# A change to a kernel

A Trainium2 kernel in raw Bass. Each change is traced through the code before it is run; then its result is given, and at the end why.

## The inputs

From the reference program:

~~~python
kernel_name = 'mk_vit_tower_d1_tok_img512_r4_0ab9c4'
~~~

The reference program's inputs, by name, type and shape:

~~~text
x: float32 [128, 3, 224, 224]
L0_tok_W: float32 [128, 2352]
L0_tok_b: float32 [128]
L0_tok_class_token: float32 [1, 128]
L0_tok_pos_embed: float32 [65, 128]
L0_attn_W_c: float32 [256, 128]
L0_ffn_ln_in_g: float32 [128]
L0_ffn_ln_in_b: float32 [128]
L0_ffn_router_w: float32 [128, 16]
L0_ffn_router_b: float32 [16]
L0_ffn_ew1: float32 [16, 128, 512]
L0_ffn_eb1: float32 [16, 512]
L0_ffn_ew2: float32 [16, 512, 128]
L0_ffn_eb2: float32 [16, 128]
L0_ffn_sw1: float32 [128, 256]
L0_ffn_sb1: float32 [256]
L0_ffn_sw2: float32 [256, 128]
L0_ffn_sb2: float32 [128]
L0_ffn_ff_ln_g: float32 [128]
L0_ffn_ff_ln_b: float32 [128]
L0_ffn_ff_w1: float32 [128, 512]
L0_ffn_ff_b1: float32 [512]
L0_ffn_ff_w2: float32 [512, 128]
L0_ffn_ff_b2: float32 [128]
~~~

## The kernel

This version passes the check below. Parts that the changes do not touch are left out, as marked.

~~~python
from contextlib import ExitStack
import numpy as np
import concourse.bass as bass
from concourse import mybir
F32 = mybir.dt.float32
F32R = mybir.dt.float32r
BF16 = mybir.dt.bfloat16
U32 = mybir.dt.uint32
I32 = mybir.dt.int32
ALU = mybir.AluOpType
ACT = mybir.ActivationFunctionType
AX = mybir.AxisListType
P = 128
D = 128
BATCH, CH, IMG, PATCH = 128, 3, 224, 28
NP = IMG // PATCH
SEQ = NP * NP
KROWS = CH * PATCH
PATCH_TILES = BATCH * SEQ // P
TILES = PATCH_TILES + 1
GT = 4
GTOK = GT * P
GIMG = GTOK // SEQ
GROUPS = PATCH_TILES // GT
TOKENS = TILES * P
E, DH, DS = 16, 512, 256
EC, SC = DH // P, DS // P
TOPK = 2
TEMP = 0.7
SHARED = 0.25
EPS = 1e-5
EROWS = 256
EH = EROWS // P
CAP = -(-TOKENS // EROWS) * EROWS + EROWS
EXPERT_TILES = (TOKENS * TOPK + E * (EROWS - 1)) // EROWS
SPARE_TILES = EXPERT_TILES - TOKENS * TOPK // EROWS
ZROWS = E * CAP + SPARE_TILES * EROWS
MAIN = 21
BLOCKS = ((0, 32), (32, 64), (64, KROWS))
EXTRA = PATCH - MAIN
W_TILES = -(-MAIN // 4)
FOURTH = 96
DVE_GAPS = [(0, 0), (0, 2), (0, 4), (1, 4), (1, 6), (1, 0), (1, 2)]
POOL_GAPS = [(0, 1), (0, 3), (0, 5), (0, 6), (0, 7), (1, 3), (1, 5), (1, 7), (1, 1)]
assert MAIN == len(BLOCKS) * EXTRA and MAIN % 4 == 1
QUADS = MAIN // 4
UNITS = QUADS + 1
HALVES = 2
HTOK, HIMG = GTOK // HALVES, GIMG // HALVES
N_LOADS = 18
EARLY = 7
SH_ORDER = list(range(GROUPS + 1))
C_ID, C_MASK, C_CLS, C_KEEP, C_IOTA, C_PREF, C_BASE, C_TILE = 0, 128, 192, 193, 194, 210, 338, 354
C_TOK, C_NONE = C_TILE + 1, C_TILE + 1 + TILES
C_CAP = C_NONE + 2
C_END = C_CAP + 2 * EH
ZW = D + 2
# ... lines 58 to 62 left out
V_LG, V_LB, V_FG, V_FB, V_TB = V_FB2 + 1, V_FB2 + 2, V_FB2 + 3, V_FB2 + 4, V_FB2 + 5
V_END = V_TB + 1
# ... lines 65 to 81 left out
def build(nc, consts, x, tok_w, tok_b, cls_tok, pos, w_c, ln_g, ln_b, r_w, r_b, ew1, eb1, ew2, eb2,
          sw1, sb1, sw2, sb2, f_g, f_b, fw1, fb1, fw2, fb2, out):
    with ExitStack() as ctx:
        def sb(name, shape, dt=F32):
            return ctx.enter_context(nc.sbuf_tensor(name, shape, dt))
        def sem(name):
            return ctx.enter_context(nc.semaphore(name))
        def dram(name, shape, dt=F32):
            return nc.dram_tensor(name, shape, dt, kind="Internal").ap()
# ... lines 91 to 115 left out
        XCOLS = GIMG * NP * IMG
        XZ = XCOLS // 4
# ... lines 118 to 122 left out
        carved = [0]
        def carve(n):
            carved[0] += n
            assert carved[0] <= 2 * XCOLS
            return region[:, carved[0] - n:carved[0]]
        W = EC * P
# ... lines 129 to 139 left out
        yout = [carve(EH * D).rearrange("p (h d) -> p h d", h=EH) for _ in range(2)]
        fw1_t = carve(DH)
        fw2_t = carve(EC * D).rearrange("p (c d) -> p c d", c=EC)
        r_res = carve(TILES * D)
        sh_res = carve(TILES * D)
        carved[0] = shared_with_stage3
        moe = carve(GT * D).rearrange("p (t d) -> p t d", t=GT)
        z4 = carve(GT * D).rearrange("p (t d) -> p t d", t=GT)
        h4T = carve(GTOK)
        ffs = carve(EC * GTOK).rearrange("p (c r) -> p c r", c=EC)
        assert carved[0] <= eh_at
        carved[0] = eh_at
        gat = [carve(GT * TOPK * D).rearrange("p (t k d) -> p t k d", t=GT, k=TOPK) for _ in range(2)]
# ... lines 153 to 166 left out
        def tm(name):
            return sb(name, [P, GT, D])
# ... lines 169 to 183 left out
        st = sb("st", [P, GT, 6])
        mv = sb("mv", [P, GT, 2])
        var1 = sb("var1", [P, GT])
        rstd1 = sb("rstd1", [P, GT])
        var2 = sb("var2", [P, 2 * GT])
        rstd2 = sb("rstd2", [P, 2 * GT])
        rs1 = sb("rs1", [P, GT])
        rs2 = sb("rs2", [P, GT])
        mx = sb("mx", [P, GT])
        sm = sb("sm", [P, GT])
        rsm = sb("rsm", [P, GT])
        st2 = sb("st2", [P, GT, 6])
        mv2 = sb("mv2", [P, GT, 2])
        gsm = sb("gsm", [P, GT])
# ... lines 198 to 204 left out
        m2 = sb("m2", [P, GT, E], BF16)
# ... lines 206 to 212 left out
        nt = sb("nt", [P, E])
# ... lines 214 to 225 left out
        bank = [ctx.enter_context(nc.psum_tensor(f"bank{i}", [P, 512], F32)) for i in range(8)]
        def tiles_of(b, w=D):
            return bank[b][:, 0:GT * w].rearrange("p (t d) -> p t d", t=GT)
# ... lines 229 to 231 left out
        SHU_BANK, SHD_BANK = (1, 6), (0, 2)
# ... lines 233 to 271 left out
        shu_done, shu_used, shr_ready = sem("shu_done"), sem("shu_used"), sem("shr_ready")
        gat_loaded = [sem(f"gat_loaded{u}") for u in range(2)]
        fw_parts, h4l_ready, mix0_done = sem("fw_parts"), sem("h4l_ready"), sem("mix0_done")
        hth_ready, htl_ready = sem("hth_ready"), sem("htl_ready")
        u_done, u_used = sem("u_done"), sem("u_used")
        shd_done, mix_done = sem("shd_done"), sem("mix_done")
        var4_ready, rstd4_ready, z4_ready, tz_done, h4T_ready = (
            sem("var4_ready"), sem("rstd4_ready"), sem("z4_ready"), sem("tz_done"), sem("h4T_ready"))
        ffd_done, res_ready, out_ready, out_stored = (
            sem("ffd_done"), sem("res_ready"), sem("out_ready"), sem("out_stored"))
        wait_carried = sem("wait_carried")
        dve_step3 = sem("dve_step3")
        A_STEPS, R_STEPS = 7, 16
        FF_BANK = (0, 1, 2, 3)
        FFD_BANK = (4, 7)
        DVE_STEPS, DVE_STEPS3 = A_STEPS + R_STEPS, 2
        def bc(ap, shape):
            return ap.to_broadcast(shape)
        def groups(eng, first, last, body):
            assert (last - first) % 2 == 0
            with eng.Fori(0, (last - first) // 2) as i:
                for j in range(first, first + 2):
                    body(i * 2 + j, j % 2, i + j // 2)
        def one(body, g):
            body(g, g % 2, g // 2)
        def plain(eng):
            eng.sem_inc(wait_carried, 1)
        def sh_tiles(i):
            return GT if SH_ORDER[i] < GROUPS else 1
        def col(n):
            return cols[:, n:n + 1]
        def half(k, u):
            return xb[k].rearrange("p (u t x) -> p u t x", u=HALVES, x=PATCH)[:, u]
        def block_parts(k, u, n):
            lo, hi = BLOCKS[n]
            buf = half(k, u)
            hi = lo + P - FOURTH
            return buf[FOURTH:P, :, n * EXTRA:(n + 1) * EXTRA], buf[lo:hi, :, MAIN:PATCH]
        def zero_gap(eng, g, b, done):
            w = XCOLS // GIMG
            eng.memset(xb[g][2 * 32:FOURTH, b * w:(b + 1) * w], 0.0).then_inc(done, 1)
        def units_before(g, u):
            return g * (HALVES * UNITS) + u * UNITS
        def zero_tails(eng, first):
            eng.wait_ge(tail_ready, 1)
            with eng.Fori(0, E // 8) as e:
                rows = [eng.value_load(tail[0:1, bass.ds(e * 4 + (first + n), 1)], min_val=0, max_val=ZROWS - EROWS)
                        for n in range(4)]
                for row in rows:
                    eng.dma_start(z_rows[bass.ds(row, EROWS)].rearrange("(p h) d -> p h d", p=P), zsrc)\
                       .then_inc(tails_zeroed, 16)
        block = ctx.enter_context(nc.Block())
        @block.sync
        def _(sp):
            def load_x(g, k, u):
                for b in range(u * HIMG, (u + 1) * HIMG):
                    if isinstance(g, int) and g < 2:
                        for eng_zeroed, order in ((gap_zeroed_dve, DVE_GAPS), (gap_zeroed_pool, POOL_GAPS)):
                            if (g, b) in order:
                                sp.wait_ge(eng_zeroed, order.index((g, b)) + 1)
                    dst = xb[k][0:KROWS].rearrange("p (b n w) -> p b n w", b=GIMG, n=NP)[:, b]
                    for c in range(CH):
                        src = x[bass.ds(g * GIMG + b, 1), c].rearrange("o (n y) w -> y (o n) w", y=PATCH)
                        sp.dma_start(dst[c:KROWS:CH], src).then_inc(x_loaded[k][u], 16)
            def reload_x(g, k, u):
                sp.wait_ge(xact_ready, units_before(g - 2, u + 1))
                load_x(g, k, u)
            def stores(r, k, h, nt=GT):
                tile = r * GT - GT if nt == GT else PATCH_TILES
                sp.wait_ge(hT_ready, r + 1)
                sp.dma_start(ht_dram[:, bass.ds(tile, nt)],
                             hT[:, 0:nt * P].rearrange("p (t c) -> p t c", t=nt)).then_inc(hT_free, 16)
                sp.wait_ge(r_ready, r + 1)
                sp.dma_start(r_dram[:, bass.ds(tile, nt)], rr[:, 0:nt]).then_inc(r_free, 16)
# ... lines 346 to 355 left out
            def step(g, k, h, nt=GT):
                reload_x(g + 2, k, 0)
                stores(g - 1, 1 - k, h - 1 + k, nt)
                reload_x(g + 2, k, 1)
# ... lines 360 to 364 left out
            def load_ht(i):
                q, nt = SH_ORDER[i], sh_tiles(i)
                sp.wait_ge(hT_free, 16 * (q + 2) if nt == GT else 16)
                if i >= 2:
                    sp.wait_ge(htl_ready, i - 1)
                sp.dma_start(ht3[i % 2][:, 0:nt * P].rearrange("p (t c) -> p t c", t=nt),
                             ht_dram[:, q * GT:q * GT + nt]).then_inc(ht_loaded[i % 2], 16)
# ... lines 372 to 387 left out
            def expert_weights(j, n):
                ex = sp.value_load(ejc[0:1, bass.ds(j, 1)], min_val=0, max_val=E - 1)
                sp.wait_ge(w1l_ready, j - 3) if n >= 4 else None
                sp.dma_start(w1b[n % 4], ew1[bass.ds(ex, 1)].rearrange("o d h -> d (o h)")).then_inc(w1_loaded[n % 4], 16)
                sp.wait_ge(down_done, j - 3) if n >= 4 else None
                sp.dma_start(w2b[n % 4], ew2[bass.ds(ex, 1)].rearrange("o (c p) d -> p (o c) d", p=P))\
                  .then_inc(w2_loaded[n % 4], 16)
            def first_row(j):
                return sp.value_load(rowj[0:1, bass.ds(j, 1)], min_val=0, max_val=ZROWS - EROWS)
            def expert_rows(j, n, row=None):
                row = first_row(j) if row is None else row
                sp.wait_ge(dstf_ready, j - 3) if n >= 4 else None
                sp.dma_start(zin[n % 4], z_rows[bass.ds(row, EROWS)].rearrange("(p h) d -> p h d", p=P))\
                  .then_inc(zin_loaded[n % 4], 16)
            def expert_loads(j, n):
                expert_rows(j, n)
                expert_weights(j, n)
# ... lines 405 to 433 left out
            def store_out(q, nt=GT):
                sp.wait_ge(out_ready, q + 2)
                res = r_res.rearrange("p (t d) -> p t d", d=D)
                for t in range(nt):
                    if nt == GT:
                        dst = out[bass.ds(q * GIMG + 2 * t, 2), 1:SEQ + 1]
                    else:
                        dst = out[:, 0]
                    sp.dma_start(dst, res[:, bass.ds(q * GT + t, 1)].rearrange("p o d -> p (o d)"))\
                      .then_inc(out_stored, 16)
            def load_gat(q, k, nt=GT):
                if not (isinstance(q, int) and q < 2):
                    sp.wait_ge(mix_done, q - 1)
                src = y_tok[0:TOPK * TOKENS].rearrange("(p t k) d -> p t (k d)", p=P, k=TOPK)
                sp.dma_start(gat[k][:, 0:nt].rearrange("p t k d -> p t (k d)"), src[:, bass.ds(q * GT, nt)])\
                  .then_inc(gat_loaded[k], 16)
            def step3(q, k, h):
                load_gat(q + 4, k)
                store_out(q)
# ... lines 453 to 469 left out
        def _(act):
# ... lines 471 to 513 left out
            def take_patch(g):
                act.wait_ge(xunit_used, units_before(g, HALVES))
                act.activation(hF[:, :], pa[:, :], ACT.Identity, bias=col(V_TB)).then_inc(hF_ready, 1)
            def take_x(g):
                act.wait_ge(t2_done, g + 1)
                act.activation(xT, t2[:, :], ACT.Copy)
                act.activation(xs[:, :, 0:SEQ - 1], t2[:, :].rearrange("p (i s) -> p i s", s=SEQ)[:, :, 0:SEQ - 1],
                               ACT.Copy).then_inc(xT_ready, 1)
            def take_z(g, k, h, nt=GT):
                if not (isinstance(g, int) and g == 0):
                    act.wait_ge(hT_free, g * 16)
                act.wait_ge(t5_done, g + 1)
                act.activation(hT[:, 0:nt * P], t5[:, 0:nt * P], ACT.Identity, scale=col(V_LG), bias=col(V_LB))\
                   .then_inc(hT_ready, 1)
            def take_r(g, k, h, nt=GT):
                if not (isinstance(g, int) and g == 0):
                    act.wait_ge(r_free, g * 16)
                act.wait_ge(rs_ready, g + 1)
                for t in range(nt):
                    ins = act.activation(rr[:, t], h2[:, t], ACT.Identity, scale=rs1[:, t:t + 1], bias=rs2[:, t:t + 1])
                ins.then_inc(r_ready, 1)
            def take_s(g):
                act.wait_ge(smax_ready, g + 1)
                act.activation(s_t[:, :, :], s_t[:, :, :], ACT.Exp).then_inc(e_ready, 1)
            def route_b(g, nt=GT):
                act.wait_ge(gate_ready, g + 1)
                act.activation(d18[:, 0:nt], d18[:, 0:nt], ACT.Exp, scale=1.0 / TEMP).then_inc(gexp_ready, 1)
            def take_a(g):
                act.wait_ge(t3_done, g + 1)
                act.activation(aT[:, :], t3[:, :], ACT.Copy).then_inc(aT_ready, 1)
            def take_c(g):
                act.wait_ge(c_done, g + 1)
                act.activation(cT[:, :], c_ps[:, :], ACT.Copy).then_inc(cT_ready, 1)
            def take_w(g, nt=GT):
                act.wait_ge(w_done, g + 1)
                act.activation(th[:, 0:nt * P], w_ps[:, 0:nt * P], ACT.Tanh, scale=0.5).then_inc(th_ready, 1)
            def ht_high(i):
                w = sh_tiles(i) * P
                act.wait_ge(ht_loaded[i % 2], i // 2 * 16 + 16)
                if i >= 2:
                    act.wait_ge(shu_done, SC * (i - 1))
                act.activation(hth[i % 2][:, 0:w], ht3[i % 2][:, 0:w], ACT.Copy).then_inc(hth_ready, 1)
            def sh_silu(i):
                w = sh_tiles(i) * P
                for c in range(SC):
                    act.wait_ge(shu_done, SC * i + c + 1)
                    if i >= 2:
                        act.wait_ge(shd_done, i - 1)
                    act.activation(shs[i % 2][:, c, 0:w], bank[SHU_BANK[c]][:, 0:w], ACT.Silu, bias=col(V_SB1 + c))\
                       .then_inc(shu_used, 1)
            def shared(i):
                sh_silu(i)
                ht_high(i + 2)
            def exp_table():
                act.activation(spare[:, :], neghalf[:, 0:1], ACT.Exp)
            def body(g, k, h, ahead=2, nt=GT, fill=False):
                def high(lo, hi):
                    if ahead:
                        copy_units(g + 1, 1 - k, lo, hi)
                def high_next(lo, hi):
                    if ahead > 1:
                        copy_units(g + 2, k, lo, hi)
# ... lines 576 to 624 left out
            def take_in(j, n):
                act.wait_ge(h2l_ready, j - 1) if n > 1 else None
                act.wait_ge(tin_done, j + 1)
                act.activation(h2T[n % 2], bank[0][:, 0:EROWS], ACT.Identity, scale=col(V_LG), bias=col(V_LB))\
                   .then_inc(h2T_ready, 1)
            def silus(j, n, ahead=True):
                ex = act.value_load(ejc[0:1, bass.ds(j, 1)], min_val=0, max_val=E - 1)
                bias = [cols[:, bass.ds(ex * EC + c, 1)] for c in range(EC)]
                for c in range(EC):
                    if c == 2 and ahead:
                        take_in(j + 1, n + 1)
                    act.wait_ge(up_done, j * EC + c + 1)
                    act.activation(ehT[n % 2][:, c], bank[1 + c][:, 0:EROWS], ACT.Silu, bias=bias[c])\
                       .then_inc(eh_ready, 1)
# ... lines 639 to 649 left out
            for j in range(EXPERT_TILES - 4, EXPERT_TILES):
                silus(j, j, ahead=j + 1 < EXPERT_TILES)
            def silu3(n, b, dst, bias, w):
                act.wait_ge(u_done, n + 1)
                act.activation(dst[:, 0:w], bank[b][:, 0:w], ACT.Silu, bias=bias).then_inc(u_used, 1)
            def z_in(q, nt=GT):
                act.wait_ge(tz_done, q + 1)
                act.activation(h4T[:, 0:nt * P], bank[5][:, 0:nt * P], ACT.Identity, scale=col(V_FG), bias=col(V_FB))
                act.activation(h4h[:, 0:nt * P], bank[5][:, 0:nt * P], ACT.Identity, scale=col(V_FG), bias=col(V_FB))\
                   .then_inc(h4T_ready, 1)
            def ff_silu(q, n, nt=GT):
                for c in range(EC):
                    silu3(n + c, FF_BANK[c], ffs[:, c], col(V_FB1 + c), nt * P)
            ht_high(EARLY)
            ht_high(EARLY + 1)
            for i in range(EARLY, EARLY + 3):
                shared(i)
            z_in(0)
            for i in range(EARLY + 3, GROUPS - 1):
                shared(i)
            sh_silu(GROUPS - 1)
            sh_silu(GROUPS)
            def step3(q, k, h, z1=GT, now=GT):
                ff_silu(q, q * EC, now)
                if z1:
                    z_in(q + 1, z1)
            groups(act, 0, GROUPS - 2, step3)
            one(step3, GROUPS - 2)
            step3(GROUPS - 1, 1, GROUPS // 2 - 1, z1=1)
            step3(GROUPS, 0, GROUPS // 2, z1=0, now=1)
        @block.gpsimd
        def _(pool):
            pool.memset(neghalf[:, :], -0.5).then_inc(neghalf_set, 1)
            pool.wait_ge(neghalf_set, 1)
            for n in range(8):
                zero_gap(pool, *POOL_GAPS[n], gap_zeroed_pool)
            pool.wait_ge(wp_t, W_TILES)
            zero_gap(pool, *POOL_GAPS[8], gap_zeroed_pool)
            pool.wait_ge(gap_zeroed_pool, len(POOL_GAPS))
            def rstd(var_ready, n, dst, var, ready):
                pool.wait_ge(var_ready, n)
                pool.tensor_tensor(dst, var, neghalf[:, 0:var.shape[1]], ALU.pow).then_inc(ready, 1)
            pool.wait_ge(memset_done, 1)
            for u in range(2):
                at = E * CAP + u * EROWS
                pool.dma_start(z_rows[at:at + EROWS].rearrange("(p h) d -> p h d", p=P), zsrc).then_inc(z_free[u], 16)
            rstd(cls_var, 1, rstd1[:, 0:1], var1[:, 0:1], cls_rstd)
            def scatter(r, k, nt=GT):
                pool.wait_ge(z_ready, r + 1)
                pool.wait_ge(pos_ready, r + 1)
                plain(pool)
                for t in range(nt):
                    for s in range(TOPK):
                        n = t * TOPK + s
                        pool.indirect_dma_start(z_rows, bass.IndirectOffsetOnAxis(posg[k][:, n:n + 1], 0),
                                                z[k][:, t], None).then_inc(z_free[k], 16)
            def norms(g):
                rstd(var1_ready, g + 1, rstd1[:, :], var1[:, :], rstd1_ready)
                rstd(var2_ready, g + 1, rstd2[:, :], var2[:, :], rstd2_ready)
            def step(g, k, h):
                norms(g)
                scatter(g - 1, 1 - k)
            norms(0)
            norms(1)
            scatter(0, 0, 1)
            groups(pool, 2, GROUPS, step)
            rstd(var2_ready, GROUPS + 1, rstd2[:, :], var2[:, :], rstd2_ready)
            scatter(GROUPS - 1, 1)
            scatter(GROUPS, 0)
            def store_y(j, n):
                pool.wait_ge(yout_ready, j + 1)
                plain(pool)
                for i in range(EH):
                    pool.indirect_dma_start(y_tok, bass.IndirectOffsetOnAxis(dsti[n % 2][:, i:i + 1], 0),
                                            yout[n % 2][:, i], None).then_inc(y_free[n % 2], 16)
            store_y(0, 0)
            store_y(1, 1)
            with pool.Fori(1, EXPERT_TILES // 2) as i:
                for n in range(2):
                    store_y(i * 2 + n, n)
            def norms3(q, nt=GT):
                rstd(var4_ready, q + 1, rstd1[:, :], var1[:, :], rstd4_ready)
                res = r_res[:, bass.ds(q * GTOK, nt * D)].rearrange("p (t d) -> p t d", t=nt)
                pool.tensor_tensor(res, res, moe[:, 0:nt], ALU.add).then_inc(res_ready, 1)
            for q in range(2):
                norms3(q)
            with pool.Fori(2, GROUPS) as q:
                norms3(q)
            norms3(GROUPS, 1)
        @block.vector
        def _(dve):
            def move_block(g, k, h, u, n):
                if n == 0:
                    dve.wait_ge(x_loaded[k][u], h * (16 * HIMG * CH) + 16 * HIMG * CH)
                dst, src = block_parts(k, u, n)
                dve.tensor_copy(dst, src).then_inc(block_moved, 1)
# ... lines 746 to 779 left out
            def link(ins):
                n[0] += 1
                ins.then_inc(dve_setup, 1)
            def settle():
                dve.wait_ge(dve_setup, n[0])
# ... lines 785 to 791 left out
            settle()
            dve.tensor_scalar(var1[:, 0:1], mv[:, 0, 1:2], EPS, None, ALU.add).then_inc(cls_var, 1)
            dve.wait_ge(cls_rstd, 1)
            dve.tensor_scalar(xcls, hcls[:, :], mv[:, 0, 0:1], rstd1[:, 0:1], ALU.subtract, ALU.mult)\
# ... lines 796 to 799 left out
            settle()
            def stats(src, nt, st, mv, link, settle):
                for t in range(nt):
                    ins = dve.bn_stats(st[:, t], src(t))
                settle(link(ins))
                plain(dve)
                for t in range(nt):
                    ins = dve.bn_aggr(mv[:, t], st[:, t])
                settle(link(ins))
            def normalise(dst, src, mv, scale, nt):
                for t in range(nt):
                    ins = dve.tensor_scalar(dst[:, t, 0:D], src[:, t], mv[:, t, 0:1], scale[:, t:t + 1],
                                            ALU.subtract, ALU.mult)
                return ins
            mask3 = bc(mask.unsqueeze(1), [P, GT, SEQ])
            def attend_norm(g, k, link, settle):
                dve.wait_ge(h_ready, g + 1)
                stats(lambda t: h[k][:, t], GT, st, mv, link, settle)
                dve.tensor_scalar(var1[:, :], mv[:, :, 1], EPS, None, ALU.add).then_inc(var1_ready, 1)
            def shared_weights():
                dve.wait_ge(sh_loaded, 48)
                dve.tensor_copy(sw1h, sw1_t).then_inc(sw_high, 1)
                dve.tensor_scalar(sw2_t, sw2_t, SHARED, None, ALU.mult).then_inc(sw_parts, 1)
                dve.tensor_scalar(sbq[:, :], sbq[:, :], SHARED, None, ALU.mult).then_inc(sw_parts, 1)
                dve.wait_ge(sw_high, 1)
                dve.tensor_tensor(sw1l, sw1_t, sw1h, ALU.subtract).then_inc(sw_parts, 1)
            def ht_low(i):
                w = sh_tiles(i) * P
                dve.wait_ge(hth_ready, i + 1)
                dve.tensor_tensor(htl[i % 2][:, 0:w], ht3[i % 2][:, 0:w], hth[i % 2][:, 0:w], ALU.subtract).then_inc(htl_ready, 1)
            def sh_rows(i):
                q, nt = SH_ORDER[i], sh_tiles(i)
                dve.wait_ge(shd_done, i + 1)
                if i == 0:
                    dve.wait_ge(sw_parts, 3)
                dve.tensor_tensor(sh_res[:, q * GTOK:q * GTOK + nt * D].rearrange("p (t d) -> p t d", t=nt),
                                  tiles_of(SHD_BANK[i % 2])[:, 0:nt], bc(sbq[:, :].unsqueeze(1), [P, nt, D]), ALU.add)\
                   .then_inc(shr_ready, 1)
            def body(r, k, h_, nt=GT, attn=True, ahead=2, fill=False):
                m = [0]
                nk = nt * TOPK
                slot = r * nk - nk if nt == GT else PATCH_TILES * TOPK
                tile = r * GT - GT if nt == GT else PATCH_TILES
                def link(ins):
                    m[0] += 1
                    ins.then_inc(dve_step, 1)
                    return m[0]
                def settle(n):
                    dve.wait_ge(dve_step, r * DVE_STEPS + n)
                def move(n):
                    if ahead:
                        move_block(r + 1, 1 - k, h_ + k, 1, n)
                def move_next(n):
                    if ahead > 1:
                        move_block(r + 2, k, h_ + 1, 0, n)
# ... lines 855 to 980 left out
            def tlink(ins):
                n[0] += 1
                ins.then_inc(tab_step, 1)
                dve.wait_ge(tab_step, n[0])
# ... lines 985 to 996 left out
            dve.scalar_tensor_tensor(out=ejt[:, 1:2], in0=ejt[:, 0:1], scalar=float(CAP), in1=tj[:, :], op0=ALU.mult,
                                     op1=ALU.add).then_inc(ejt_ready, 1)
            dve.wait_ge(tej_done, 1)
            tlink(dve.tensor_scalar(ejc[:, :], bank[6][0:1, 0:EXPERT_TILES], float(E - 1), None, ALU.min))
# ... lines 1001 to 1004 left out
            dve.wait_ge(tab_ready, 1)
            def rows_out(j, n, h_):
                ex = dve.value_load(ejc[0:1, bass.ds(j, 1)], min_val=0, max_val=E - 1)
                bias = eb2_rows[:, bass.ds(ex * D, D)]
                if n > 1:
                    dve.wait_ge(y_free[n % 2], h_ * (16 * EH))
                dve.wait_ge(dstf_ready, j + 1)
                dve.tensor_tensor(dsti[n % 2][:, :], dstf[:, bass.ds(j * EH, EH)],
                                  cst[:, C_CAP + n % 2 * EH:C_CAP + (n % 2 + 1) * EH], ALU.min)
                dve.wait_ge(down_done, j + 1)
                dve.tensor_tensor(yout[n % 2], bank[5 + n % 2][:, 0:EROWS].rearrange("p (h d) -> p h d", h=EH),
                                  bc(bias.unsqueeze(1), [P, EH, D]), ALU.add).then_inc(yout_ready, 1)
            def split_w1(j, n, h):
                dve.wait_ge(up_done, j * EC - EC) if n > 1 else None
                dve.wait_ge(w1_loaded[n % 4], h * 16 + 16)
                dve.tensor_copy(w1h[n % 2], w1b[n % 4]).then_inc(w1h_ready, 1)
                dve.wait_ge(w1h_ready, j + 1)
                dve.tensor_tensor(w1l[n % 2], w1b[n % 4], w1h[n % 2], ALU.subtract).then_inc(w1l_ready, 1)
            def split_rows(j, n):
                dve.wait_ge(up_done, j * EC - EC) if n > 1 else None
                dve.wait_ge(h2T_ready, j + 1)
                dve.tensor_copy(h2h[n % 2], h2T[n % 2]).then_inc(h2h_ready, 1)
                dve.scalar_tensor_tensor(out=dstf[:, bass.ds(j * EH, EH)].unsqueeze(2), in0=zin[n % 4][:, :, D + 1:ZW],
                                         scalar=ejb[:, bass.ds(j, 1)], in1=zin[n % 4][:, :, D:D + 1],
                                         op0=ALU.is_equal, op1=ALU.add).then_inc(dstf_ready, 1)
                dve.wait_ge(h2h_ready, j + 1)
                dve.tensor_tensor(h2l[n % 2], h2T[n % 2], h2h[n % 2], ALU.subtract).then_inc(h2l_ready, 1)
            def step2(j, n, q=0):
                static = isinstance(j, int)
                if not static or j + 1 < EXPERT_TILES:
                    split_rows(j + 1, n + 1)
                if not static or j + 2 < EXPERT_TILES:
                    split_w1(j + 2, n + 2, q + (n + 2) // 4)
                if n >= 1 and not (static and j > EXPERT_TILES):
                    rows_out(j - 1, n - 1, q * 2 + (n - 1) // 2)
# ... lines 1040 to 1048 left out
            def fb2_rows(g, nt=GT):
                dve.wait_ge(r_loaded, g * 16 + 16)
                res = r_res[:, bass.ds(g * GTOK, nt * D)].rearrange("p (t d) -> p t d", t=nt)
                dve.tensor_tensor(res, res, bc(fbq[:, :].unsqueeze(1), [P, nt, D]), ALU.add)
# ... lines 1053 to 1061 left out
            for j in range(EXPERT_TILES - 4, EXPERT_TILES + 1):
                step2(j, j)
            def add_rows(q, k, s, nt, done):
                for t in range(nt):
                    sh = sh_res[:, bass.ds(q * GTOK + t * D, D)]
                    w = w_all[:, bass.ds(q * (GT * TOPK) + (t * TOPK + s), 1)]
                    ins = dve.scalar_tensor_tensor(out=moe[:, t], in0=gat[k][:, t, TOPK - 1 - s], scalar=w,
                                                   in1=sh if s == 0 else moe[:, t], op0=ALU.mult, op1=ALU.add)
                ins.then_inc(done, 1)
            def mix0(q, k, h_, nt=GT):
                dve.wait_ge(gat_loaded[k], h_ * 16 + 16)
                if not (isinstance(q, int) and q == 0):
                    dve.wait_ge(z4_ready, q)
                    dve.wait_ge(res_ready, q)
                add_rows(q, k, 0, nt, mix0_done)
            def step_of(q, at):
                dve.wait_ge(dve_step3, q * DVE_STEPS3 + at)
            def mix1(q, k, h_, nt=GT):
                dve.wait_ge(mix0_done, q + 1)
                add_rows(q, k, 1, nt, mix_done)
            def mix_stats(q, nt=GT):
                dve.wait_ge(mix_done, q + 1)
                for t in range(nt):
                    ins = dve.bn_stats(st[:, t], moe[:, t])
                ins.then_inc(dve_step3, 1)
            def norm(q, nt=GT):
                step_of(q, 1)
                plain(dve)
                for t in range(nt):
                    ins = dve.bn_aggr(mv[:, t], st[:, t])
                ins.then_inc(dve_step3, 1)
                step_of(q, 2)
                dve.tensor_scalar(var1[:, 0:nt], mv[:, 0:nt, 1], EPS, None, ALU.add).then_inc(var4_ready, 1)
            def h4_low(q, nt=GT):
                dve.wait_ge(h4T_ready, q + 1)
                dve.tensor_tensor(h4l[:, 0:nt * P], h4T[:, 0:nt * P], h4h[:, 0:nt * P], ALU.subtract).then_inc(h4l_ready, 1)
            def z_out(q, nt=GT):
                dve.wait_ge(rstd4_ready, q + 1)
                if not (isinstance(q, int) and q == 0):
                    dve.wait_ge(tz_done, q)
                normalise(z4, moe, mv, rstd1, nt).then_inc(z4_ready, 1)
            def out3(q, k, nt=GT):
                dve.wait_ge(res_ready, q + 1)
                dve.wait_ge(ffd_done, q + 1)
                res = r_res[:, bass.ds(q * GTOK, nt * D)].rearrange("p (t d) -> p t d", t=nt)
                dve.tensor_tensor(res, tiles_of(FFD_BANK[k])[:, 0:nt], res, ALU.add).then_inc(out_ready, 1)
            def step3(q, k, h_, out=GT, m1=GT, m2=GT):
                if m1:
                    norm(q + 1, m1)
                    z_out(q + 1, m1)
                if out:
                    out3(q - 1, 1 - k, out)
                if m2:
                    mix0(q + 2, k, h_ + 1, m2)
                if m1:
                    h4_low(q + 1, m1)
                if m2:
                    mix1(q + 2, k, h_ + 1, m2)
                    mix_stats(q + 2, m2)
            dve.sem_inc(out_ready, 1)
            ht_low(EARLY)
            ht_low(EARLY + 1)
            for i in range(EARLY, EARLY + 3):
                ht_low(i + 2)
                if i > EARLY:
                    sh_rows(i - 1)
            dve.wait_ge(r_loaded, 16 * (GROUPS + 1))
            dve.wait_ge(shr_ready, EARLY)
            mix0(0, 0, 0)
            mix1(0, 0, 0)
            mix_stats(0)
            norm(0)
            z_out(0)
            for i in range(EARLY + 3, EARLY + 5):
                ht_low(i + 2)
                sh_rows(i - 1)
            h4_low(0)
            mix0(1, 1, 0)
            mix1(1, 1, 0)
            mix_stats(1)
            for i in range(EARLY + 5, GROUPS + 1):
                if i + 2 <= GROUPS:
                    ht_low(i + 2)
                sh_rows(i - 1)
            sh_rows(GROUPS)
            dve.wait_ge(shr_ready, GROUPS + 1)
# ... lines 1148 to 1155 left out
        def _(pe):
# ... lines 1157 to 1159 left out
            for s in range(MAIN):
                ins = pe.transpose(bank[s // 4][:, (s % 4) * P:(s % 4 + 1) * P], wlaid[:, :, s], ident)
                if s % 4 == 3 or s == MAIN - 1:
                    ins.then_inc(wp_t, 1)
            def patch(g, lo, hi):
                for n in range(lo, hi):
                    u, i = divmod(n, UNITS)
                    pe.wait_ge(xact_ready, units_before(g, u) + (i + 1))
                    out_cols = pa[:, u * HTOK:(u + 1) * HTOK]
                    for s in range(4 * i, min(4 * i + 4, MAIN)):
                        cols_in = xquad[i][:, s % 4 // 2, :, s % 2] if i < QUADS else xlast[:, :]
                        ins = pe.matmul(out_cols, wp[:, s], cols_in, start=s == 0, stop=s == MAIN - 1)
                    ins.then_inc(xunit_used, 1)
            def transposes(dst, src, nt, done):
                for t in range(nt):
                    ins = pe.transpose(dst(t), src(t), ident)
                ins.then_inc(done, 1)
            def scores(g):
                pe.wait_ge(xT_ready, g + 1)
                pe.wait_ge(dve_step, g * DVE_STEPS + H2_STEP)
                for t in range(GT):
                    ins = pe.matmul(s_ps[:, t], xT[:, t * P:(t + 1) * P],
                                    xs[:, 2 * t:2 * t + 2].rearrange("p i s -> p (i s)"), start=True, stop=True)
                ins.then_inc(s_done, 1)
            def context(g):
                pe.wait_ge(vp_ready, g + 1)
                pe.wait_ge(aT_ready, g + 1)
                for t in range(GT):
                    ins = pe.matmul(c_ps[:, t * P:(t + 1) * P], vp[:, t], aT[:, t * P:(t + 1) * P], start=True, stop=True)
                ins.then_inc(c_done, 1)
            def t_th(g, nt=GT):
                pe.wait_ge(th_ready, g + 1)
                transposes(lambda t: t4[:, t], lambda t: th[:, t * P:(t + 1) * P], nt, t4_done)
            def t_zz(g, k, nt=GT):
                pe.wait_ge(z_ready, g + 1)
                transposes(lambda t: t5[:, t * P:(t + 1) * P], lambda t: z[k][:, t, 0:D], nt, t5_done)
            def gates(g, k, nt=GT):
                pe.wait_ge(hT_ready, g + 1)
                for t in range(nt):
                    ins = pe.matmul(l_ps[:, t], hT[:, t * P:(t + 1) * P], rw[:, :], start=True, stop=True)
                ins.then_inc(l_done, 1)
            def ranks(g, nt=GT):
                pe.wait_ge(m2_ready, g + 1)
                pe.matmul(p_ps[:, 0:nt], pref[:, :], m2[:, 0:nt], start=True, stop=False)
                ins = pe.matmul(p_ps[:, nt], ones[:, :], m2[:, nt - 1], start=False, stop=nt == 1)
                for s in range(nt - 1):
                    if s == 0:
                        pe.matmul(p_ps[:, 1:nt], ones[:, :], m2[:, 0:nt - 1], start=False, stop=False)
                    else:
                        pe.matmul(p_ps[:, 1 + s:nt + 1], ones[:, :], m2[:, 0:nt - s], start=False, stop=False)
                if nt > 1:
                    ins = pe.matmul(p_ps[:, nt], ones[:, :], m2[:, 0], start=False, stop=True)
                ins.then_inc(p_done, 1)
            def sh_up(i):
                w = sh_tiles(i) * P
                pe.wait_ge(htl_ready, i + 1)
                terms = ((sw1h, hth), (sw1h, htl), (sw1l, hth))
                for c in range(SC):
                    if i > 0:
                        pe.wait_ge(shu_used, SC * (i - 1) + c + 1)
                    for n, (wt, v) in enumerate(terms):
                        ins = pe.matmul(bank[SHU_BANK[c]][:, 0:w], wt[:, c * P:(c + 1) * P], v[i % 2][:, 0:w],
                                        start=n == 0, stop=n == len(terms) - 1)
                    ins.then_inc(shu_done, 1)
            def sh_down(i):
                pe.wait_ge(shu_used, SC * (i + 1))
                if i >= 2:
                    pe.wait_ge(shr_ready, i - 1)
                for t in range(sh_tiles(i)):
                    for c in range(SC):
                        ins = pe.matmul(bank[SHD_BANK[i % 2]][:, t * P:(t + 1) * P], shs[i % 2][:, c, t * P:(t + 1) * P],
                                        sw2_t[:, c], start=c == 0, stop=c == SC - 1)
                ins.then_inc(shd_done, 1)
            def body(g, k, h, ahead=True, nt=GT, fill=False):
                def patches(lo, hi):
                    if ahead:
                        patch(g + 1, lo, hi)
# ... lines 1237 to 1302 left out
            def t_in(j, n, h):
                pe.wait_ge(zin_loaded[n % 4], h * 16 + 16)
                if n > 0:
                    pe.wait_ge(h2T_ready, j)
                for i in range(EH):
                    ins = pe.transpose(bank[0][:, i * P:(i + 1) * P], zin[n % 4][:, i, 0:D], ident)
                ins.then_inc(tin_done, 1)
            def up(j, n, h):
                pe.wait_ge(h2l_ready, j + 1)
                pe.wait_ge(w1l_ready, j + 1)
                terms = ((w1h, h2h), (w1h, h2l), (w1l, h2h))
                for c in range(EC):
                    if n > 0:
                        pe.wait_ge(eh_ready, j * EC + (c + 1 - EC))
                    for i, (w, v) in enumerate(terms):
                        ins = pe.matmul(bank[1 + c][:, 0:EROWS], w[n % 2][:, c * P:(c + 1) * P], v[n % 2],
                                        start=i == 0, stop=i == len(terms) - 1)
                    ins.then_inc(up_done, 1)
            def down(j, n, h):
                pe.wait_ge(w2_loaded[n % 4], h * 16 + 16)
                if n > 1:
                    pe.wait_ge(yout_ready, j - 1)
                pe.wait_ge(eh_ready, j * EC + EC)
                for i in range(EH):
                    for c in range(EC):
                        ins = pe.matmul(bank[5 + n % 2][:, i * P:(i + 1) * P], ehT[n % 2][:, c, i * P:(i + 1) * P],
                                        w2b[n % 4][:, c], start=c == 0, stop=c == EC - 1)
                ins.then_inc(down_done, 1)
            def step2(j, n, h, first=0):
                if not (isinstance(j, int) and j + 1 >= EXPERT_TILES):
                    t_in(j + 1, n + 1, h + (n % 4 + 1) // 4)
                if not (isinstance(j, int) and j >= EXPERT_TILES):
                    up(j, n, h)
                if n - 1 >= first and not (isinstance(j, int) and j > EXPERT_TILES):
                    down(j - 1, n - 1, h - (n % 4 == 0))
            pe.wait_ge(shr_ready, EARLY)
            t_in(0, 0, 0)
            for j in range(4):
# ... lines 1341 to 1346 left out
            def in_parts(dst, c, terms, nt):
                for i, (w, v) in enumerate(terms):
                    ins = pe.matmul(dst, w[:, c * P:(c + 1) * P], v[:, 0:nt * P], start=i == 0, stop=i == len(terms) - 1)
                ins.then_inc(u_done, 1)
            def t_z(q, nt=GT):
                pe.wait_ge(z4_ready, q + 1)
                transposes(lambda t: bank[5][:, t * P:(t + 1) * P], lambda t: z4[:, t], nt, tz_done)
            def ff_up(q, nt=GT):
                pe.wait_ge(h4l_ready, q + 1)
                for c in range(EC):
                    in_parts(bank[FF_BANK[c]][:, 0:nt * P], c, ((fw1h, h4h), (fw1h, h4l), (fw1l, h4h)), nt)
            def ff_down(q, k, nt=GT):
                if not (isinstance(q, int) and q == 0):
                    pe.wait_ge(out_ready, q)
                for c in range(EC):
                    pe.wait_ge(u_used, q * EC + c + 1)
                    for t in range(nt):
                        ins = pe.matmul(bank[FFD_BANK[k]][:, t * P:(t + 1) * P], ffs[:, c, t * P:(t + 1) * P], fw2_t[:, c],
                                        start=c == 0 and t == 0, stop=c == EC - 1 and t == nt - 1)
                ins.then_inc(ffd_done, 1)
            pe.wait_ge(w3_loaded, 48)
            pe.wait_ge(fw_parts, 1)
            pe.wait_ge(yout_ready, EXPERT_TILES)
            for i in range(EARLY, EARLY + 3):
                sh_up(i)
                if i > EARLY:
# ... lines 1373 to 1375 left out
                sh_up(i)
                sh_down(i - 1)
            sh_down(GROUPS)
            pe.wait_ge(shr_ready, GROUPS + 1)
            def step3(q, k, h, z1=GT, now=GT):
                ff_up(q, now)
                if z1:
                    t_z(q + 1, z1)
                ff_down(q, k, now)
            step3(0, 0, 0)
            groups(pe, 1, GROUPS - 1, step3)
            step3(GROUPS - 1, 1, GROUPS // 2 - 1, z1=1)
            step3(GROUPS, 0, GROUPS // 2, z1=0, now=1)
_INS = ["x", "L0_tok_W", "L0_tok_b", "L0_tok_class_token", "L0_tok_pos_embed", "L0_attn_W_c", "L0_ffn_ln_in_g",
        "L0_ffn_ln_in_b", "L0_ffn_router_w", "L0_ffn_router_b", "L0_ffn_ew1", "L0_ffn_eb1", "L0_ffn_ew2", "L0_ffn_eb2",
        "L0_ffn_sw1", "L0_ffn_sb1", "L0_ffn_sw2", "L0_ffn_sb2", "L0_ffn_ff_ln_g", "L0_ffn_ff_ln_b", "L0_ffn_ff_w1",
        "L0_ffn_ff_b1", "L0_ffn_ff_w2", "L0_ffn_ff_b2"]
def kernel(**inputs):
# ... lines 1394 to 1401 left out
    for name, a in arrays.items():
        args.append(nc.dram_tensor(name, a.shape, _mybir.dt.from_np(a.dtype), kind="ExternalInput").ap())
    out = nc.dram_tensor("out_0", (BATCH, SEQ + 1, D), _mybir.dt.float32, kind="ExternalOutput").ap()
# ... lines 1405 to 1408 left out
~~~

## The check

Each version is built for the chip and then run in the instruction-level simulator with its race detector on. The run must end, and the outputs must be finite and agree with the reference within bounds. A version can fail by a data race, a semaphore race, a deadlock, NaN or inf, wrong values, a read of memory that it has not written, or a refusal by the build. The simulator fills memory that was never written with NaN and refuses most reads of bytes that still belong to an earlier tile. The race detector takes semaphore waits and drains, with what follows from them, as order. Queue order serves between TensorE's matmuls and transposes, except in the row-tile case below; on another engine it does not order a compute instruction's write after an earlier compute instruction's read, whatever the distance. It also counts as data races, when nothing orders them, two engines on one PSUM bank and 32-partition quadrant, reads included; two matmuls from different row tiles of one tiling mode into one bank and quadrant; and two Pool instructions in which different Q7 cores both read or both write the same 16 partitions, the cores being counted from each operand's start partition. A wait on an engine's compute instruction covers its earlier compute instructions. Most reads of SBUF or PSUM bytes last written under another tensor's name are refused, padding included.

## Change 1, to the kernel above

~~~diff
--- before.py
+++ after.py
@@ -143,7 +143,7 @@
         r_res = carve(TILES * D)
         sh_res = carve(TILES * D)
         carved[0] = shared_with_stage3
-        moe = carve(GT * D).rearrange("p (t d) -> p t d", t=GT)
+        moe = [carve(GT * D).rearrange("p (t d) -> p t d", t=GT) for _ in range(2)]
         z4 = carve(GT * D).rearrange("p (t d) -> p t d", t=GT)
         h4T = carve(GTOK)
         ffs = carve(EC * GTOK).rearrange("p (c r) -> p c r", c=EC)
@@ -188,6 +188,7 @@
         var2 = sb("var2", [P, 2 * GT])
         rstd2 = sb("rstd2", [P, 2 * GT])
         rs1 = sb("rs1", [P, GT])
+        nmr = sb("nmr", [P, GT])
         rs2 = sb("rs2", [P, GT])
         mx = sb("mx", [P, GT])
         sm = sb("sm", [P, GT])
@@ -275,8 +276,8 @@
         hth_ready, htl_ready = sem("hth_ready"), sem("htl_ready")
         u_done, u_used = sem("u_done"), sem("u_used")
         shd_done, mix_done = sem("shd_done"), sem("mix_done")
-        var4_ready, rstd4_ready, z4_ready, tz_done, h4T_ready = (
-            sem("var4_ready"), sem("rstd4_ready"), sem("z4_ready"), sem("tz_done"), sem("h4T_ready"))
+        var4_ready, rstd4_ready, nmr_ready, z4_ready, tz_done, h4T_ready = (
+            sem("var4_ready"), sem("rstd4_ready"), sem("nmr_ready"), sem("z4_ready"), sem("tz_done"), sem("h4T_ready"))
         ffd_done, res_ready, out_ready, out_stored = (
             sem("ffd_done"), sem("res_ready"), sem("out_ready"), sem("out_stored"))
         wait_carried = sem("wait_carried")
@@ -657,20 +658,31 @@
                 act.activation(h4T[:, 0:nt * P], bank[5][:, 0:nt * P], ACT.Identity, scale=col(V_FG), bias=col(V_FB))
                 act.activation(h4h[:, 0:nt * P], bank[5][:, 0:nt * P], ACT.Identity, scale=col(V_FG), bias=col(V_FB))\
                    .then_inc(h4T_ready, 1)
-            def ff_silu(q, n, nt=GT):
-                for c in range(EC):
+            def z_norm(q, k, nt=GT):
+                act.wait_ge(nmr_ready, q + 1)
+                if not (isinstance(q, int) and q == 0):
+                    act.wait_ge(tz_done, q)
+                for t in range(nt):
+                    ins = act.activation(z4[:, t], moe[k][:, t], ACT.Identity, scale=rstd1[:, t:t + 1], bias=nmr[:, t:t + 1])
+                ins.then_inc(z4_ready, 1)
+            def ff_silu(q, n, lo, hi, nt=GT):
+                for c in range(lo, hi):
                     silu3(n + c, FF_BANK[c], ffs[:, c], col(V_FB1 + c), nt * P)
             ht_high(EARLY)
             ht_high(EARLY + 1)
             for i in range(EARLY, EARLY + 3):
                 shared(i)
+            z_norm(0, 0)
             z_in(0)
             for i in range(EARLY + 3, GROUPS - 1):
                 shared(i)
             sh_silu(GROUPS - 1)
             sh_silu(GROUPS)
             def step3(q, k, h, z1=GT, now=GT):
-                ff_silu(q, q * EC, now)
+                ff_silu(q, q * EC, 0, 1, now)
+                if z1:
+                    z_norm(q + 1, 1 - k, z1)
+                ff_silu(q, q * EC, 1, EC, now)
                 if z1:
                     z_in(q + 1, z1)
             groups(act, 0, GROUPS - 2, step3)
@@ -727,15 +739,16 @@
             with pool.Fori(1, EXPERT_TILES // 2) as i:
                 for n in range(2):
                     store_y(i * 2 + n, n)
-            def norms3(q, nt=GT):
+            def norms3(q, k, h, nt=GT):
+                if not (isinstance(q, int) and q == 0):
+                    pool.wait_ge(z4_ready, q)
                 rstd(var4_ready, q + 1, rstd1[:, :], var1[:, :], rstd4_ready)
                 res = r_res[:, bass.ds(q * GTOK, nt * D)].rearrange("p (t d) -> p t d", t=nt)
-                pool.tensor_tensor(res, res, moe[:, 0:nt], ALU.add).then_inc(res_ready, 1)
+                pool.tensor_tensor(res, res, moe[k][:, 0:nt], ALU.add).then_inc(res_ready, 1)
             for q in range(2):
-                norms3(q)
-            with pool.Fori(2, GROUPS) as q:
-                norms3(q)
-            norms3(GROUPS, 1)
+                one(norms3, q)
+            groups(pool, 2, GROUPS, norms3)
+            norms3(GROUPS, 0, 0, 1)
         @block.vector
         def _(dve):
             def move_block(g, k, h, u, n):
@@ -1065,26 +1078,26 @@
                 for t in range(nt):
                     sh = sh_res[:, bass.ds(q * GTOK + t * D, D)]
                     w = w_all[:, bass.ds(q * (GT * TOPK) + (t * TOPK + s), 1)]
-                    ins = dve.scalar_tensor_tensor(out=moe[:, t], in0=gat[k][:, t, TOPK - 1 - s], scalar=w,
-                                                   in1=sh if s == 0 else moe[:, t], op0=ALU.mult, op1=ALU.add)
+                    ins = dve.scalar_tensor_tensor(out=moe[k][:, t], in0=gat[k][:, t, TOPK - 1 - s], scalar=w,
+                                                   in1=sh if s == 0 else moe[k][:, t], op0=ALU.mult, op1=ALU.add)
                 ins.then_inc(done, 1)
-            def mix0(q, k, h_, nt=GT):
+            def mix(q, k, h_, nt=GT):
                 dve.wait_ge(gat_loaded[k], h_ * 16 + 16)
-                if not (isinstance(q, int) and q == 0):
-                    dve.wait_ge(z4_ready, q)
-                    dve.wait_ge(res_ready, q)
+                if not (isinstance(q, int) and q < 2):
+                    dve.wait_ge(z4_ready, q - 1)
+                    dve.wait_ge(res_ready, q - 1)
                 add_rows(q, k, 0, nt, mix0_done)
+                dve.wait_ge(mix0_done, q + 1)
+                add_rows(q, k, 1, nt, mix_done)
+                dve.wait_ge(mix_done, q + 1)
+                for t in range(nt):
+                    ins = dve.bn_stats(st[:, t], moe[k][:, t])
+                ins.then_inc(dve_step3, 1)
             def step_of(q, at):
                 dve.wait_ge(dve_step3, q * DVE_STEPS3 + at)
-            def mix1(q, k, h_, nt=GT):
-                dve.wait_ge(mix0_done, q + 1)
-                add_rows(q, k, 1, nt, mix_done)
-            def mix_stats(q, nt=GT):
-                dve.wait_ge(mix_done, q + 1)
-                for t in range(nt):
-                    ins = dve.bn_stats(st[:, t], moe[:, t])
-                ins.then_inc(dve_step3, 1)
             def norm(q, nt=GT):
+                if not (isinstance(q, int) and q == 0):
+                    dve.wait_ge(nmr_ready, q)
                 step_of(q, 1)
                 plain(dve)
                 for t in range(nt):
@@ -1092,32 +1105,28 @@
                 ins.then_inc(dve_step3, 1)
                 step_of(q, 2)
                 dve.tensor_scalar(var1[:, 0:nt], mv[:, 0:nt, 1], EPS, None, ALU.add).then_inc(var4_ready, 1)
+            def shift(q, nt=GT):
+                dve.wait_ge(rstd4_ready, q + 1)
+                dve.scalar_tensor_tensor(out=nmr[:, 0:nt], in0=mv[:, 0:nt, 0], scalar=-1.0, in1=rstd1[:, 0:nt],
+                                         op0=ALU.mult, op1=ALU.mult).then_inc(nmr_ready, 1)
             def h4_low(q, nt=GT):
                 dve.wait_ge(h4T_ready, q + 1)
                 dve.tensor_tensor(h4l[:, 0:nt * P], h4T[:, 0:nt * P], h4h[:, 0:nt * P], ALU.subtract).then_inc(h4l_ready, 1)
-            def z_out(q, nt=GT):
-                dve.wait_ge(rstd4_ready, q + 1)
-                if not (isinstance(q, int) and q == 0):
-                    dve.wait_ge(tz_done, q)
-                normalise(z4, moe, mv, rstd1, nt).then_inc(z4_ready, 1)
             def out3(q, k, nt=GT):
                 dve.wait_ge(res_ready, q + 1)
                 dve.wait_ge(ffd_done, q + 1)
                 res = r_res[:, bass.ds(q * GTOK, nt * D)].rearrange("p (t d) -> p t d", t=nt)
                 dve.tensor_tensor(res, tiles_of(FFD_BANK[k])[:, 0:nt], res, ALU.add).then_inc(out_ready, 1)
             def step3(q, k, h_, out=GT, m1=GT, m2=GT):
-                if m1:
-                    norm(q + 1, m1)
-                    z_out(q + 1, m1)
+                if m2:
+                    mix(q + 2, k, h_ + 1, m2)
+                    norm(q + 2, m2)
                 if out:
                     out3(q - 1, 1 - k, out)
-                if m2:
-                    mix0(q + 2, k, h_ + 1, m2)
                 if m1:
                     h4_low(q + 1, m1)
                 if m2:
-                    mix1(q + 2, k, h_ + 1, m2)
-                    mix_stats(q + 2, m2)
+                    shift(q + 2, m2)
             dve.sem_inc(out_ready, 1)
             ht_low(EARLY)
             ht_low(EARLY + 1)
@@ -1127,18 +1136,16 @@
                     sh_rows(i - 1)
             dve.wait_ge(r_loaded, 16 * (GROUPS + 1))
             dve.wait_ge(shr_ready, EARLY)
-            mix0(0, 0, 0)
-            mix1(0, 0, 0)
-            mix_stats(0)
+            mix(0, 0, 0)
             norm(0)
-            z_out(0)
+            shift(0)
             for i in range(EARLY + 3, EARLY + 5):
                 ht_low(i + 2)
                 sh_rows(i - 1)
             h4_low(0)
-            mix0(1, 1, 0)
-            mix1(1, 1, 0)
-            mix_stats(1)
+            mix(1, 1, 0)
+            norm(1)
+            shift(1)
             for i in range(EARLY + 5, GROUPS + 1):
                 if i + 2 <= GROUPS:
                     ht_low(i + 2)
@@ -1355,15 +1362,16 @@
                 pe.wait_ge(h4l_ready, q + 1)
                 for c in range(EC):
                     in_parts(bank[FF_BANK[c]][:, 0:nt * P], c, ((fw1h, h4h), (fw1h, h4l), (fw1l, h4h)), nt)
-            def ff_down(q, k, nt=GT):
-                if not (isinstance(q, int) and q == 0):
+            def ff_down(q, k, lo, hi, nt=GT):
+                if lo == 0 and not (isinstance(q, int) and q == 0):
                     pe.wait_ge(out_ready, q)
-                for c in range(EC):
+                for c in range(lo, hi):
                     pe.wait_ge(u_used, q * EC + c + 1)
                     for t in range(nt):
                         ins = pe.matmul(bank[FFD_BANK[k]][:, t * P:(t + 1) * P], ffs[:, c, t * P:(t + 1) * P], fw2_t[:, c],
                                         start=c == 0 and t == 0, stop=c == EC - 1 and t == nt - 1)
-                ins.then_inc(ffd_done, 1)
+                if hi == EC:
+                    ins.then_inc(ffd_done, 1)
             pe.wait_ge(w3_loaded, 48)
             pe.wait_ge(fw_parts, 1)
             pe.wait_ge(yout_ready, EXPERT_TILES)
@@ -1379,9 +1387,10 @@
             pe.wait_ge(shr_ready, GROUPS + 1)
             def step3(q, k, h, z1=GT, now=GT):
                 ff_up(q, now)
+                ff_down(q, k, 0, EC // 2, now)
                 if z1:
                     t_z(q + 1, z1)
-                ff_down(q, k, now)
+                ff_down(q, k, EC // 2, EC, now)
             step3(0, 0, 0)
             groups(pe, 1, GROUPS - 1, step3)
             step3(GROUPS - 1, 1, GROUPS // 2 - 1, z1=1)
~~~

### Trace

1. The hunks, in order.
   - `moe` becomes a list of two [P, 4, 128] buffers. The later carves `z4`, `h4T` and `ffs` move up 512 columns, under `assert carved[0] <= eh_at`.
   - New SBUF tensor `nmr` [P, 4].
   - New semaphore `nmr_ready`.
   - ScalarE: new `z_norm` writes `z4`; `ff_silu` takes a range; `z_norm(0, 0)` precedes `z_in(0)`; `step3` puts `z_norm(q + 1)` after the first silu.
   - Pool: `norms3` waits on `z4_ready` and reads `moe[k]`; its loop becomes `groups(pool, 2, GROUPS, norms3)`.
   - VectorE: `mix0`, `mix1` and `mix_stats` merge into `mix`; `norm` waits on `nmr_ready`; new `shift`; `z_out` is removed; `step3` and the prologue are reordered.
   - TensorE: `ff_down` is split at EC // 2 = 2 around `t_z(q + 1)`.

2. Constants: SEQ = 64, PATCH_TILES = 64, GROUPS = 16, GTOK = 512, EC = 4. The stage-3 carve now takes 1024 + 512 + 512 + 2048 = 4096 columns, against 3584 before. `shared_with_stage3` and `eh_at` are set on omitted lines, so the total cannot be formed. An overrun would trip the printed assert. `nmr` adds 16 payload bytes per partition. The semaphore total is also partly out of view.

3. Does group parity match on every engine? Pool's Fori gives j = 2, 3, hence q = 2, 3, 4, ... with k = 0, 1, 0; the last call `norms3(GROUPS, 0, 0, 1)` uses k = 0 for q = 16. ScalarE calls `z_norm(q + 1, 1 - k)`: q = 14, k = 0 gives buffer 1 for group 15, and q = 15, k = 1 gives buffer 0 for group 16 with one tile. VectorE's `mix(q + 2, k, h_ + 1)` keeps parity and the old `gat_loaded` count. All agree.

4. Is `moe[k]` overwritten while read? `mix(q)` replaces group q-2, whose readers are `z_norm(q-2)` and the Pool add of `norms3(q-2)`. The waits are `z4_ready, q - 1` and `res_ready, q - 1`, exactly the counts after group q-2. For q = 2 both are 1; for q = 16 both are 15. Groups 0 and 1 skip them, being first in their buffers. Closed on both readers.

5. Does the single `st` and `mv` survive moving `mix` and `norm` forward? `bn_stats` of q+2 follows `norm(q + 1)`, which waited for `step_of(q + 1, 2)`, so `bn_aggr` has finished reading `st`. `bn_aggr` of q+2 overwrites `mv`, whose last reader is `shift(q + 1)`; `dve.wait_ge(nmr_ready, q)` called with q+2 needs q+2 increments, the last from `shift(q + 1)`. Counts on `dve_step3` remain two per group: stats, then aggregate, each waited before the next.

6. `var1` is single too. `norm(q)` writes it after `nmr_ready` reached q. That increment came from `shift(q-1)`, which waited for `rstd4_ready` at q, so Pool's `pow` for q-1 has read it. For q = 1 the chain is nmr_ready 1, rstd4_ready 1.

7. Who may still read `rstd1` when Pool rewrites it for q? The readers are `shift(q-1)` and `z_norm(q-1)`. `pool.wait_ge(z4_ready, q)` covers `z_norm(q-1)`, which itself waited for `nmr_ready` at q, so `shift(q-1)` is covered too. The removed `z_out` no longer reads it.

8. `nmr` is written by `shift(q)` after `rstd4_ready` reached q+1. Pool raised that after `z4_ready` reached q, so ScalarE has finished reading the old `nmr`. First read: `z_norm(0)` waits for `nmr_ready` 1, raised by the instruction that writes it. The last group writes column 0 and reads `nmr[:, 0:1]`. The value is -mean*rstd, so scale and bias give (x-mean)*rstd, the former `normalise`. Float scalar and same-shaped fp32 SBUF inputs suit VectorE, and the Trainium skill's ScalarE page gives ACTIVATE per-partition scale and bias operands.

9. The removed `z_out` carried `tz_done, q`; `z_norm` carries it instead, protecting `z4` from overwriting while `t_z(q-1)` reads. Bank 5: `t_z(q + 1)` waits for `z4_ready` q+2; that ScalarE increment follows `z_in(q)` on the same engine, covering its PSUM read. `h4h` and `h4T`: `z_in(q + 1)` waits for `tz_done` q+2, which follows `ff_up(q)`, itself after `h4l_ready` q+1. Their readers are therefore finished.

10. TensorE split: bank 4 or 7 stays open for accumulation while `t_z` writes bank 5. Does the transpose clear the sum? The PSUM page of the Trainium skill confines `first_mm` clearing to the output's own bank, so no. `start` still fires only at c = 0, t = 0, and `stop` at c = 3. The `out_ready` wait belongs to the lo = 0 call, and `ffd_done` is raised once, by the hi = 4 call. `ffs` and banks 0-3 are reused only after `u_done` of `ff_up(q)`, issued after the whole `ff_down(q-1)`, while `ff_up(q)` follows `h4T_ready`, hence all silus of q-1.

11. Deadlock in the prologue? ScalarE stops at `z_norm(0)` after `shared(EARLY + 2)`. VectorE's first loop needs `ht_high` up to EARLY + 4, issued by that call, and `sh_rows` up to EARLY + 1. Then mix(0) and norm(0) raise `var4_ready` 1, Pool raises `rstd4_ready` 1, and `shift(0)` releases `z_norm(0)`. Later `shift(1)` needs `norms3(1)`, which needs `z4_ready` 1, already attainable. Where `t_z(0)` stands on TensorE is on an omitted line; it previously had to feed `z_in(0)` at this same place.

12. Middle trip, q = 5. TensorE: `ff_down(5, ..., 0, 2)` needs `u_used` 22, that is silus c = 0, 1. ScalarE puts `z_norm(6)` between them, needing `nmr_ready` 7 and `tz_done` 6. `t_z(5)` was in TensorE step 4. `shift(6)` is in VectorE step 4, after `h4_low(5)`, which needs `z_in(5)` from ScalarE step 4; its Pool dependency `norms3(6)` needs `z4_ready` 6, `z_norm(5)` of ScalarE step 4. `out3(3)` there needs `ffd_done` 4, from TensorE step 3. All dependencies lie earlier, so there is no cycle.

13. Does `mix` before `out3` cross the SP queue? `mix(7)` in step 5 needs the gather for group 7, issued by SP step 3 before `store_out(3)`. SP step 4 has `load_gat(8)` waiting for `mix_done` 7, met by mix(6) in VectorE step 4. No store waits ahead of a needed gather.

14. Tail: ScalarE and TensorE step 15 handle one tile, needing `shift(16)` from VectorE step 14 with m2 = 1; step 16 has z1 = 0 and still runs all four silus. The calls of VectorE `step3` are partly omitted, but its signature is unchanged and m1 = m2 = 0 reduces it to `out3`.

15. Could moved `z4`, `h4T` and `ffs` meet a live aliased buffer? `z_norm(0)` is downstream of `mix(0)`, which follows the expert phase on VectorE and a gather of `y_tok`. Aliases set on omitted lines are the remaining uncertainty.

16. No printed line leaves a fault. The riskiest new access is Pool's overwrite of `rstd1` while ScalarE uses it as a scale; `pool.wait_ge(z4_ready, q)` closes it. The forecast is a pass, with residual risk in the unseen carve offsets.

Verdict before the run: it passes the check (chance of passing: 88 in 100).

### Result

The version passed the check. It also gave the right result on a Trainium2 chip.

## Why change 1 passed

A near version deadlocked:

~~~text
DeadlockException: Deadlock detected!
simulate(): machine quiescent with 42 timeline(s) still parked — deadlock:
  core 0 I-2760: parked on SemWait { wait: SyncWait { sync_type: semaphore, id: 220, ant_name: Some("nmr_ready"), wait_mode: sem_ge_reg, wait_value: None, wait_reg: Some("Activation_tmp_2756") }, receive_overhead_ns: 4 }
  core 0 I-3085: parked on SemWait { wait: SyncWait { sync_type: semaphore, id: 221, ant_name: Some("z4_ready"), wait_mode: sem_ge_reg, wait_value: None, wait_reg: Some("Pool_tmp_3070") }, receive_overhead_ns: 8 }
[cut]
~~~

From that version to this one (the hunks that bear on the fault; 3 others are left out):

~~~diff
--- before.py
+++ after.py
@@ -675,22 +675,19 @@
             z_norm(0, 0)
             z_in(0)
-            for i in range(EARLY + 3, EARLY + 6):
-                shared(i)
-            z_norm(1, 1)
-            for i in range(EARLY + 6, GROUPS - 1):
+            for i in range(EARLY + 3, GROUPS - 1):
                 shared(i)
             sh_silu(GROUPS - 1)
             sh_silu(GROUPS)
-            def step3(q, k, h, z2=GT, z1=GT, now=GT):
+            def step3(q, k, h, z1=GT, now=GT):
                 ff_silu(q, q * EC, 0, 1, now)
-                if z2:
-                    z_norm(q + 2, k, z2)
+                if z1:
+                    z_norm(q + 1, 1 - k, z1)
                 ff_silu(q, q * EC, 1, EC, now)
                 if z1:
                     z_in(q + 1, z1)
             groups(act, 0, GROUPS - 2, step3)
-            step3(GROUPS - 2, 0, GROUPS // 2 - 1, z2=1)
-            step3(GROUPS - 1, 1, GROUPS // 2 - 1, z2=0, z1=1)
-            step3(GROUPS, 0, GROUPS // 2, z2=0, z1=0, now=1)
+            one(step3, GROUPS - 2)
+            step3(GROUPS - 1, 1, GROUPS // 2 - 1, z1=1)
+            step3(GROUPS, 0, GROUPS // 2, z1=0, now=1)
         @block.gpsimd
         def _(pool):
~~~

The easiest place to break is ScalarE's `step3`. `z_norm(q + 1, 1 - k, z1)` sits between silu 0 and the other silus, and any unmet wait there also blocks `z_in(q + 1)` behind it. It waits for `nmr_ready` q+2, raised by `shift(q + 1)` in VectorE's previous step. It also waits for `tz_done` q+1, raised by `t_z(q)` in TensorE's previous step. Both are already ahead of it, so no cycle forms.

The near version issued `z_norm(q + 2, k, z2)` at that spot, which needs `nmr_ready` q+3. `shift(q + 2)` stands behind `h4_low(q + 1)` on VectorE. That needs `h4T_ready` q+2 from `z_in(q + 1)`, still behind the parked `z_norm`. This matches I-2760, an Activation register wait on `nmr_ready`. I-3085, a Pool wait on `z4_ready`, is likely `norms3` held for that parked `z_norm`.

A second cycle lay behind the first: `tz_done` q+2 needs `t_z(q + 1)`, placed after `ff_down(q, k, 0, EC // 2, now)`, which needs silu c = 1. The message does not show that one. The deciding rule, in-order issue on each engine with a wait blocking what follows, comes from the code, and the message fits it.

The trace in hindsight. The forecast was right. Step 12 decided it: it traced `nmr_ready` 7 and `tz_done` 6 to step 4 of VectorE and TensorE, the exact ordering the near version lost.

Step 13 is false in "No store waits ahead of a needed gather": `store_out(2)` stands ahead of `load_gat(7)` on the SP queue, waiting for `out_ready` 4. It is harmless because `out3(2)` in VectorE step 3 raises it, before `mix(7)` in step 5.

Step 14 is false in "step 15 handle one tile": `now` stays GT, so feed-forward 15 handles four tiles; only `z_norm`, `t_z` and `z_in` for group 16 handle one.

Step 4 names too few readers: `bn_stats` in `mix(q-2)` also reads that buffer. It is harmless because `step_of(q-2, 1)` in `norm(q-2)` waits for it.

Step 10 is false that banks 0-3 are reused only after `u_done` of `ff_up(q)`: `ff_up(q)` itself rewrites them before that increment. Its next clause, that `ff_up(q)` follows all silus of q-1, is what protects them.

Steps 2, 11, 14 and 15 leaned on omitted lines; the pass settles their doubts about space, the `t_z(0)` position, the tail calls and aliases.

To carry over. When a stage is moved earlier on one in-order engine, trace each semaphore it waits on to its producer, and check that the producer's own queue is not waiting for something now issued behind the moved stage.
